# Decoder layer: causal self-attention, windowed latent cross-attention and ternary feed-forward

A Trainium2 kernel in raw Bass, and a series of changes to it. Each change is traced through the code, then its result is given.

The kernel makes two passes over 16 tiles of 128 rows. The first normalises each tile, runs self-attention and stores the residual result in `x1_dram`; the second reloads it for cross-attention through compressed keys and a feed-forward with ternary weights. `sweep` drives each pass as a software pipeline from step -2 to step 19, with the middle steps in a runtime loop, so that one step of an engine handles several tiles at different stages. Most per-tile SBUF buffers have two slots picked by tile parity `p`, and PSUM is divided into `bank[0]` to `bank[3]` and the four banks of `quad`. Every order between engines comes from explicit semaphores, most of them raised once per tile and waited for as a tile count.

## The inputs

The reference program's inputs, by name, type and shape:

~~~text
x: float32 [32, 64, 256]
ctx_2048: float32 [32, 64, 256]
itok_BxS_0_1023: int32 [32, 64]
L0_attn_weight_qkv: float32 [768, 256]
L0_attn_weight_out: float32 [256, 256]
L0_xattn_W_kvc: float32 [256, 64]
L0_xattn_W_dq: float32 [256, 96]
L0_xattn_W_uq: float32 [96, 2048]
L0_xattn_W_qr: float32 [96, 1024]
L0_xattn_W_uk: float32 [64, 2048]
L0_xattn_W_kr: float32 [64, 64]
L0_xattn_W_uv: float32 [64, 2048]
L0_xattn_W_o: float32 [2048, 256]
L0_ffn_weight: float32 [256, 256]
L0_ffn_bias: float32 [256]
~~~

## The kernel

This version passes the check below. Parts that the changes do not touch are left out, as marked.

~~~python
from contextlib import ExitStack
import numpy as np
import concourse.bass as bass
from concourse import mybir
P = 128
E = 256
KT = E // P
NT = 16
L, N = 32, 64
H = 16
DH = 16
NPT = P // L
BPT = P // N
HP = H // 2
KVC, QC, R, HD = 64, 96, 64, 128
LOOKBACK = 8
NEG = -1e30
LN_EPS = 1e-5
Q_EPS = 1e-8
QB = 127.0
ROUND = 12582912.0
SELF_SCALE = DH ** -0.5
CROSS_SCALE = float(np.float32(1.0) / np.sqrt(HD + R).astype(np.float32))
ALU = mybir.AluOpType
ACT = mybir.ActivationFunctionType
AX = mybir.AxisListType
# ... lines 27 to 29 left out
def need(eng, sem, count):
    if not isinstance(count, int) or count > 0:
        eng.wait_ge(sem, count)
def live(t):
    return not isinstance(t, int) or 0 <= t < NT
def upto(t):
    return min(t, NT) if isinstance(t, int) else t
def nth(t, p):
    return 8 * (t - p + 2)
def sweep(eng, step, first):
    for i in range(-2, 2 * first):
        step(i, i % 2)
    with eng.Fori(first, NT // 2 - 1) as j:
        for p in range(2):
            step(2 * j + p, p)
    for i in range(NT - 2, NT + 4):
        step(i, i % 2)
def decoder_layer(nc, x, ctx_t, seg, w_qkv_t, w_out_t, w_kvc, w_kvc_t, w_dq, w_uq_t, w_qr,
                  w_uk_t, w_kr, w_uv_t, w_o, w_ff, b_ff, ident_c, causal_c, parity_c,
                  cos_c, sin_c, kidx_c, x1_dram, out):
    with ExitStack() as ctx:
        def sb(name, shape, dt=F32):
            return ctx.enter_context(nc.sbuf_tensor(name, shape, dt))
        def sem(name):
            return ctx.enter_context(nc.semaphore(name))
        bank = [ctx.enter_context(nc.psum_tensor(f"bank{i}", [P, 512], F32)) for i in range(4)]
        quad = ctx.enter_context(nc.psum_tensor("quad", [P, 4, 512], F32))
# ... lines 57 to 70 left out
        window4 = window[:, :, :].rearrange("p t (b k) -> p t b k", b=BPT)
        wqkv = sb("wqkv", [P, KT, 3 * E])
        wout = sb("wout", [P, KT, E])
        wk = sb("wk", [P, KT, KVC + R])
# ... lines 75 to 101 left out
        xh = sb("xh", [P, 2, E])
        xt = sb("xt", [P, 2, KT, P])
        qt = sb("qt", [P, 2, 2, P])
        kx = sb("kx", [P, 2, 2, 2, P])
# ... lines 106 to 151 left out
        pe_begun, dve_begun = sem("pe_begun"), sem("dve_begun")
        ident_b_made, seg_made, window_steps, ternary_steps, products_ps, products = (sem(s) for s in (
            "ident_b_made", "seg_made", "window_steps", "ternary_steps", "products_ps", "products"))
        x_in = [sem(f"x_in{p}") for p in range(2)]
        x1_out = [sem(f"x1_out{p}") for p in range(2)]
# ... lines 157 to 159 left out
        a_stat, a_mean, a_var, a_rstd, a_xh = (sem(s) for s in ("a_stat", "a_mean", "a_var", "a_rstd", "a_xh"))
        a_xt_ps, a_xt, a_qk_ps, a_qk, a_v_ps, a_v = (sem(s) for s in (
            "a_xt_ps", "a_xt", "a_qk_ps", "a_qk", "a_v_ps", "a_v"))
        a_s_ps, a_masked, a_max, a_diff, a_exp, a_sum, a_rec, a_norm, a_pt = (sem(s) for s in (
            "a_s_ps", "a_masked", "a_max", "a_diff", "a_exp", "a_sum", "a_rec", "a_norm", "a_pt"))
# ... lines 165 to 182 left out
        out_rows = out.rearrange("(t b) n e -> t (b n) e", b=BPT)
        a_t = bank[0][:, 0:E].rearrange("p (k t) -> p k t", k=KT)
        a_qkp = bank[1][:, :].rearrange("p (f t) -> p f t", f=4)
        a_vp = bank[2][:, 0:E]
        a_y = bank[3][:, 0:E]
        heads = quad[:, :, 0:P].rearrange("p n (g j l) -> p n g j l", g=KT, j=2)
# ... lines 189 to 199 left out
        def add_rope(eng, p, g, done):
            for s in range(2):
                own = rows[1 - s]
                eng.tensor_tensor(q_heads[p][own, s, 4 * g:4 * g + 4, :], q_rope[own, 4 * g:4 * g + 4, :],
                                  q_sw[own, 4 * g:4 * g + 4, :], ALU.add).then_inc(done, 1)
        product_kinds = [("ternary", 0), ("gamma", 0), ("keys", 0)] + [("queries", g) for g in range(4)] + [("values", g) for g in range(4)]
        product_turns = {NT - 1: range(0, 6), NT: (6,), NT + 3: range(7, 11)}
        block = ctx.enter_context(nc.Block())
        @block.sync
        def _(eng):
            def load_x(t, p):
                need(eng, a_stat, t - 1)
                eng.dma_start(xall[:, t, :], x_cols[t]).then_inc(x_in[p], 16)
            load_x(0, 0)
            load_x(1, 1)
            eng.dma_start(parity[:, :], parity_c).then_inc(in_masks, 16)
            eng.dma_start(causal[:, :], causal_c).then_inc(in_masks, 16)
            eng.dma_start(wout[:, :, :], w_out_t.rearrange("(k p) f -> p k f", p=P)).then_inc(in_wout, 16)
            eng.dma_start(seg_i[:, :, :], seg).then_inc(in_window, 16)
            eng.dma_start(kidx[:, :], kidx_c).then_inc(in_window, 16)
            eng.dma_start(wff[:, :, :], w_ff.rearrange("(k p) f -> p k f", p=P)).then_inc(in_ffn_w, 16)
            eng.dma_start(bias_b[:, :], b_ff.to_broadcast([P, E])).then_inc(in_ffn_w, 16)
            def load_cross_weights():
                eng.dma_start(cos_t[:, :], cos_c).then_inc(in_cross_w, 16)
                eng.dma_start(sin_t[:, :], sin_c).then_inc(in_cross_w, 16)
                eng.dma_start(wk[:, :, 0:KVC], w_kvc.rearrange("(k p) c -> p k c", p=P)).then_inc(in_cross_w, 16)
                w_qr_pairs = w_qr.rearrange("q (h s r) -> s q h r", h=HP, s=2)
                for s in range(2):
                    eng.dma_start(wq_rope[:, :, R * (1 - s):R * (2 - s)], w_qr_pairs[s]).then_inc(in_cross_w, 16)
                for dst, src in ((wkvc_t, w_kvc_t), (wkr, w_kr)):
                    eng.dma_start(dst[:, :], src).then_inc(in_cross_w, 16)
                eng.dma_start(wdq[:, :, :], w_dq.rearrange("(k p) c -> p k c", p=P)).then_inc(in_cross_w, 16)
                for dst, src in ((wuq_t[:, :, :], w_uq_t), (wuk_t, w_uk_t), (wuv_t, w_uv_t), (wo, w_o)):
                    eng.dma_start(dst, src).then_inc(in_cross_w, 16)
            def store_x1(t, p):
                eng.wait_ge(a_x1, t + 1)
                eng.dma_start(x1_cols[t], x1[:, p, :]).then_inc(x1_out[p], 16)
            def step_a(i, p):
                if live(i + 2) and not (isinstance(i, int) and i < 0):
                    load_x(i + 2, p)
                if isinstance(i, int) and i == 1:
                    load_cross_weights()
                if live(i - 2):
                    store_x1(i - 2, p)
            sweep(eng, step_a, 2)
            for p in range(2):
                eng.wait_ge(x1_out[p], 16 * NT // 2)
            def load_b(t, p):
                need(eng, b_stat, t - 1)
                eng.dma_start(xall[:, t, :], x1_rows[t]).then_inc(x1_in[p], 16)
                need(eng, b_kvn_ps, t - 1)
                eng.dma_start(ctxt[:, p, :, :], ctx_t[t].rearrange("p (k t) -> p k t", k=KT)).then_inc(ctx_in[p], 16)
            def store_out(t, p):
                eng.wait_ge(c_out, t + 1)
                eng.dma_start(out_rows[t], res[:, p, :]).then_inc(out_done[p], 16)
            def swap_halves(t):
                eng.wait_ge(b_q_out, 4 * t + 2)
                for to, half in halves:
                    eng.dma_start(q_sw[to, :, :], q_rope[half, :, :]).then_inc(q_swapped, 16)
            def step_b(i, p):
                if live(i + 2):
                    load_b(i + 2, p)
                if live(i + 1):
                    swap_halves(i + 1)
                if live(i - 3):
                    store_out(i - 3, 1 - p)
            sweep(eng, step_b, 3)
            for p in range(2):
                eng.wait_ge(out_done[p], 16 * NT // 2)
# ... lines 269 to 274 left out
            def inverse_root(t, p, mean, mvt, vet, var, rt, done):
                eng.wait_ge(mean, t + 1)
                eng.tensor_tensor(vet[:, p, :], mvt[:, p, 1:2], ln_eps[:, :], ALU.add).then_inc(var, 1)
                eng.wait_ge(var, t + 1)
                eng.tensor_tensor(rt[:, p, :], vet[:, p, :], neg_half[:, :], ALU.pow).then_inc(done, 1)
# ... lines 280 to 293 left out
            def step_a(i, p):
                if live(i):
                    submax(i, p, L, a_max, a_exp, a_diff)
                if live(i + 2):
                    inverse_root(i + 2, p, a_mean, mv, ve, a_var, rstd, a_rstd)
                if live(i):
                    normalise(i, p, L, a_rec, a_pt, 1, a_norm)
                if isinstance(i, int) and i == NT:
                    eng.wait_ge(seg_made, 1)
                    eng.tensor_tensor(window4, kidx[:, None, None, :].to_broadcast([P, NT, BPT, N]),
                                      seg_f[:, :, :, None].to_broadcast([P, NT, BPT, N]), ALU.subtract).then_inc(window_steps, 1)
            sweep(eng, step_a, 2)
            def biased(t, p):
                eng.wait_ge(c_x2, t + 1)
                need(eng, c_out, t - 1)
                eng.tensor_tensor(x2b[:, p, :], x2[:, p, :], bias_b[:, :], ALU.add).then_inc(c_x2b, 1)
            def add_feed_forward(t, p):
                eng.wait_ge(c_ffs, t + 1)
                eng.wait_ge(c_x2b, t + 1)
                if live(t - 2):
                    eng.wait_ge(out_done[p], nth(t - 2, p))
                eng.tensor_tensor(res[:, p, :], ffs[:, p, :], x2b[:, p, :], ALU.add).then_inc(c_out, 1)
            def inverse_rms(t, p):
                need(eng, c_xq, t - 1)
                eng.wait_ge(c_vq, t + 1)
                eng.tensor_tensor(rq[:, p, :], vq[:, p, :], neg_half[:, :], ALU.pow).then_inc(c_rq, 1)
# ... lines 320 to 345 left out
        def _(eng):
            eng.dma_start(ident[:, :], ident_c).then_inc(in_ident, 16)
            for k in range(KT):
                eng.dma_start(wqkv[:, k, :], w_qkv_t[k * P:(k + 1) * P, :]).then_inc(in_wqkv, 16)
            eng.wait_ge(fills, 1)
            eng.activation(table_loaded[:, :], ones[:, 0:1], ACT.Exp)
            def x_t(t, p, made, used, done, src):
                eng.wait_ge(made, t + 1)
                need(eng, used, t - 1)
                eng.activation(xt[:, p, :, :], src, ACT.Copy).then_inc(done, 1)
            def even_heads_out(t, p):
                eng.wait_ge(a_o_ps, t + 1)
                need(eng, a_o, t - 1)
                eng.activation(ot_even[:, p, :].rearrange("p (g n l) -> p n g l", g=KT, n=NPT), heads[:, :, :, 0, :], ACT.Copy,
                               scale=parity[:, 0:1]).then_inc(a_o_even, 1)
            def exps(t, p, width, scale, diff, normed, done):
                eng.wait_ge(diff, t + 1)
                need(eng, normed, t - 1)
                eng.activation(pe[:, p, 0:H * width], sd[:, p, 0:H * width], ACT.Exp, scale=scale).then_inc(done, 1)
            def queries_keys(t, p):
                eng.wait_ge(a_qk_ps, t + 1)
                need(eng, a_s_ps, t - 1)
                if isinstance(t, int) and t == 0:
                    eng.wait_ge(in_masks, 32)
                eng.activation(qt[:, p, :, :], a_qkp[:, 0:2, :], ACT.Copy)
                for j in range(2):
                    last = eng.activation(kx[:, p, :, j, :], a_qkp[:, 2:4, :], ACT.Copy, scale=parity[:, j:j + 1])
                last.then_inc(a_qk, 1)
            def values(t, p):
                eng.wait_ge(a_v_ps, t + 1)
                need(eng, a_o_ps, t - 1)
                eng.activation(vs[:, p, :], a_vp, ACT.Copy).then_inc(a_v, 1)
            def step_a(i, p):
                if live(i):
                    exps(i, p, L, SELF_SCALE, a_diff, a_norm, a_exp)
                if live(i - 1):
                    even_heads_out(i - 1, 1 - p)
                if live(i + 1):
                    queries_keys(i + 1, 1 - p)
                    values(i + 1, 1 - p)
                if live(i + 2):
                    x_t(i + 2, p, a_xt_ps, a_v_ps, a_xt, a_t)
                if isinstance(i, int):
                    if i == 1:
                        eng.wait_ge(in_ident, 16)
                        eng.activation(ident_b[:, :], ident[:, :], ACT.Copy).then_inc(ident_b_made, 1)
                    for n in product_turns.get(i, ()):
                        product_out(n)
            def product_out(n):
                eng.wait_ge(products_ps, n + 1)
                src = bank[n % 3]
                kind, g = product_kinds[n]
                if kind == "ternary":
                    out_t, src = wff_t[:, :, :], src[:, 0:E].bitcast(BF16).rearrange("p (k n) -> p k n", k=KT)
                elif kind == "gamma":
                    out_t, src = gamma_b[:, :], src[:, 0:E]
                elif kind == "keys":
                    out_t, src = wk[:, :, KVC:KVC + R], src[:, 0:KT * R].rearrange("p (k r) -> p k r", k=KT)
                elif kind == "queries":
                    out_t, src = wq_latent[:, 2 * g:2 * g + 2, :].rearrange("q h c -> q (h c)"), src[0:QC, 0:4 * KVC]
                else:
                    out_t, src = wvo[:, 2 * g:2 * g + 2, :].rearrange("q h c -> q (h c)"), src[:, :]
                eng.activation(out_t, src, ACT.Copy).then_inc(products, 1)
            sweep(eng, step_a, 2)
            def keys_out(t, p):
                eng.wait_ge(b_k_ps, t + 1)
                need(eng, b_st_ps, t - 1)
                need(eng, b_k, t)
                eng.activation(kall[:, p, 0, :], b_kp, ACT.Copy)
                for to, half in halves[2:]:
                    last = eng.activation(k_sw[to, :], b_kp[half, :], ACT.Copy)
                last.then_inc(b_k_out, 1)
            def keys_turned(t, p):
                eng.wait_ge(b_k, t + 1)
                for s in range(2):
                    last = eng.activation(kall[rows[s], p, 1, :], kall[rows[1 - s], p, 0, :], ACT.Copy)
                last.then_inc(b_k_turned, 1)
            def keys_rows(t, p):
                eng.wait_ge(b_kvn_ps, t + 1)
                need(eng, b_c_ps, t - 1)
                eng.activation(kvn[:, p, :], b_kvnp, ACT.Copy).then_inc(b_kvn, 1)
            def scores_t(t, p):
                eng.wait_ge(b_st_ps, t + 1)
                need(eng, b_s_ps, t - 1)
                eng.activation(st[:, p, :].rearrange("p (h s q) -> p s h q", h=HP, s=2),
                               quad[:, 0:2, :].rearrange("p s (h q) -> p s h q", h=HP), ACT.Copy).then_inc(b_st, 1)
            def p_t(t, p, s):
                eng.wait_ge(b_pt_ps, 2 * t + s + 1)
                need(eng, b_c_ps, t - 1)
                eng.activation(pt[:, p, 512 * s:512 * s + 512], quad[:, s, :], ACT.Copy).then_inc(b_pt, 1)
            def q_c(t, p):
                eng.wait_ge(b_qc_ps, t + 1)
                need(eng, b_q_ps, 4 * (t - 1))
                eng.activation(qct[:, p, :], b_qcp, ACT.Copy).then_inc(b_qc, 1)
            def contexts(t, p):
                eng.wait_ge(b_c_ps, t + 1)
                need(eng, b_y_ps, t - 1)
                eng.activation(ctxo[:, p, :, :].rearrange("p h (b q) -> p b h q", b=BPT),
                               quad[:, 2:4, :].rearrange("p b (h q) -> p b h q", h=HP), ACT.Copy).then_inc(b_c, 1)
            def queries_rope_out(t, p, g):
                eng.wait_ge(b_q_ps, 4 * t + g + 1)
                need(eng, b_st_ps, t - 1)
                need(eng, (b_q_first, b_q_second)[g], 2 * t)
                eng.activation(q_rope[:, 4 * g:4 * g + 4, :].rearrange("p h t -> p (h t)"), bank[g][:, :], ACT.Copy).then_inc(b_q_out, 1)
            def queries_latent_out(t, p, g):
                eng.wait_ge(b_q_ps, 4 * t + g + 3)
                for s in range(2):
                    last = eng.activation(q_heads[p][rows[s], s, 4 * g:4 * g + 4, :],
                                          bank[g][rows[s], :].rearrange("p (h t) -> p h t", h=4), ACT.Copy)
                last.then_inc(b_q_out, 1)
# ... lines 456 to 462 left out
            def x_q_t(t, p):
                eng.wait_ge(c_t_ps, t + 1)
                need(eng, c_y_ps, t - 1)
                eng.activation(xqt[:, p, :, :], c_tp, ACT.Copy).then_inc(c_t, 1)
            def step_b(i, p):
                first = isinstance(i, int) and i == 0
                last = isinstance(i, int) and i >= NT
                if live(i) and not first:
                    scores_t(i, p)
                if live(i + 1):
                    queries_rope_out(i + 1, 1 - p, 0)
                    queries_rope_out(i + 1, 1 - p, 1)
                if live(i - 2) and not last:
                    squares(i - 2, p)
                if first:
                    scores_t(i, p)
                if live(i + 1):
                    keys_turned(i + 1, 1 - p)
                if live(i - 1):
                    p_t(i - 1, 1 - p, 0)
                    p_t(i - 1, 1 - p, 1)
                if last and live(i - 2):
                    squares(i - 2, p)
                if live(i + 2):
                    keys_out(i + 2, p)
                    x_t(i + 2, p, b_xt_ps, b_qc_ps, b_xt, b_t)
                if live(i + 1):
                    queries_latent_out(i + 1, 1 - p, 0)
                if live(i - 1):
                    contexts(i - 1, 1 - p)
                if live(i + 2):
                    q_c(i + 2, p)
                if live(i + 1):
                    keys_rows(i + 1, 1 - p)
                    queries_latent_out(i + 1, 1 - p, 1)
                if live(i):
                    exps(i, p, N, CROSS_SCALE, b_diff, b_norm, b_exp)
                if live(i - 2):
                    x_q_t(i - 2, p)
            sweep(eng, step_b, 3)
        @block.tensor
        def _(eng):
            def transpose_x(t, p, ready, freed, free_at, dst, done):
                eng.wait_ge(ready, t + 1)
                need(eng, freed, free_at)
                for k in range(KT):
                    last = eng.transpose(dst[:, k, :], xh[:, p, k * P:(k + 1) * P], ident[:, :])
                last.then_inc(done, 1)
            def qkv(t, p):
                eng.wait_ge(a_xt, t + 1)
                need(eng, a_qk, t)
                if isinstance(t, int) and t == 0:
                    eng.wait_ge(in_wqkv, 32)
                for f in range(4):
                    for k in range(KT):
                        last = eng.matmul(a_qkp[:, f, :], wqkv[:, k, f * P:(f + 1) * P], xt[:, p, k, :],
                                          start=k == 0, stop=k == KT - 1)
                last.then_inc(a_qk_ps, 1)
                need(eng, a_v, t)
                for k in range(KT):
                    last = eng.matmul(a_vp, xt[:, p, k, :], wqkv[:, k, 2 * E:3 * E], start=k == 0, stop=k == KT - 1)
                last.then_inc(a_v_ps, 1)
            def scores_a(t, p):
                eng.wait_ge(a_qk, t + 1)
                need(eng, a_masked, t)
                need(eng, a_o, t - 1)
                eng.sem_inc(pe_begun, 1)
                for g in range(2):
                    for n in range(NPT):
                        for r in range(4):
                            last = eng.matmul(quad[32 * n:32 * n + 32, r, g * 64:g * 64 + 64],
                                              qt[32 * r:32 * r + 32, p, g, 32 * n:32 * n + 32],
                                              kx[32 * r:32 * r + 32, p, g, :, 32 * n:32 * n + 32],
                                              start=True, stop=True)
                last.then_inc(a_s_ps, 1)
            def weigh_a(t, p):
                eng.wait_ge(a_masked, upto(t + 2))
                eng.wait_ge(a_v, t + 1)
                eng.wait_ge(a_pt, t + 1)
                eng.sem_inc(pe_begun, 1)
                ptv = pt[:, p, 0:512].rearrange("p (r g c) -> p r g c", r=4, g=2)
                for g in range(2):
                    for r in range(4):
                        for n in range(NPT):
                            last = eng.matmul(quad[32 * r:32 * r + 32, n, g * 64:g * 64 + 64],
                                              vs[32 * n:32 * n + 32, p, 32 * (4 * g + r):32 * (4 * g + r) + 32],
                                              ptv[32 * n:32 * n + 32, r, g, :], start=True, stop=True)
                last.then_inc(a_o_ps, 1)
            def project_a(t, p):
                eng.wait_ge(a_o, t + 1)
                need(eng, a_x1, t)
                if isinstance(t, int) and t == 0:
                    eng.wait_ge(in_wout, 16)
                for k in range(KT):
                    last = eng.matmul(a_y, ot[:, p, k, :], wout[:, k, :], start=k == 0, stop=k == KT - 1)
                last.then_inc(a_y_ps, 1)
            def product(n):
                kind, g = product_kinds[n]
                dst = bank[n % 3]
                if n < 3:
                    eng.wait_ge((a_xt, a_qk, a_v)[n], NT)
                else:
                    eng.wait_ge(products, n - 2)
                if kind == "ternary":
                    eng.wait_ge(ident_b_made, 1)
                    eng.wait_ge(ternary_steps, 6)
                    turned = dst[:, 0:E].bitcast(BF16).rearrange("p (k n) -> p k n", k=KT)
                    for k in range(KT):
                        for m in range(KT):
                            last = eng.transpose(turned[:, k, m * P:(m + 1) * P], wff_q[:, m, k * P:(k + 1) * P], ident_b[:, :])
                elif kind == "gamma":
                    for m in range(KT):
                        last = eng.matmul(dst[:, m * P:(m + 1) * P], ones[:, :], gamma_d[:, m, :], start=True, stop=True)
                elif kind == "keys":
                    eng.wait_ge(in_cross_w, 16 * 12)
                    for k in range(KT):
                        last = eng.matmul(dst[:, k * R:(k + 1) * R], wkvc_t[:, k * P:(k + 1) * P], wkr[:, :], start=True, stop=True)
                elif kind == "queries":
                    for h in range(4):
                        last = eng.matmul(dst[0:QC, h * KVC:(h + 1) * KVC], wuq_t[:, 4 * g + h, :], wuk_t[:, 4 * g + h, :],
                                          start=True, stop=True)
                else:
                    for h in range(4):
                        c = 64 * (h % 2)
                        last = eng.matmul(dst[c:c + KVC, (h // 2) * E:(h // 2 + 1) * E], wuv_t[:, 4 * g + h, :], wo[:, 4 * g + h, :],
                                          start=True, stop=True)
                last.then_inc(products_ps, 1)
            def step_a(i, p):
                if live(i):
                    scores_a(i, p)
                if live(i - 2):
                    project_a(i - 2, p)
                if live(i - 1):
                    weigh_a(i - 1, 1 - p)
                if live(i + 1):
                    qkv(i + 1, 1 - p)
                if live(i + 2):
                    transpose_x(i + 2, p, a_xh, a_xt, i + 2, a_t, a_xt_ps)
                if isinstance(i, int):
                    for n in product_turns.get(i, ()):
                        product(n)
            eng.wait_ge(in_ident, 16)
            sweep(eng, step_a, 2)
            def keys(t, p):
                eng.wait_ge(ctx_in[p], nth(t, p))
                need(eng, b_kvn, t - 1)
                need(eng, c_ffs, t - 4)
                for k in range(KT):
                    last = eng.matmul(b_kp, wk[:, k, :], ctxt[:, p, k, :], start=k == 0, stop=k == KT - 1)
                last.then_inc(b_k_ps, 1)
            def key_rows(t, p):
                eng.wait_ge(b_k_out, upto(t + 2))
                need(eng, c_ffs, t - 3)
                for k in range(KT):
                    last = eng.matmul(b_kvnp, ctxt[:, p, k, :], wk[:, k, 0:KVC], start=k == 0, stop=k == KT - 1)
                last.then_inc(b_kvn_ps, 1)
            def q_c(t, p):
                eng.wait_ge(b_xt, t + 1)
                for k in range(KT):
                    last = eng.matmul(b_qcp, wdq[:, k, :], xt[:, p, k, :], start=k == 0, stop=k == KT - 1)
                last.then_inc(b_qc_ps, 1)
            def queries(t, p, kind, groups):
                w = (wq_rope, wq_latent)[kind]
                eng.wait_ge(b_qc, t + 1)
                for g in groups:
                    need(eng, b_q_out, 4 * t + 2 * kind + g - 1)
                    for h in range(4):
                        last = eng.matmul(bank[g][:, h * P:(h + 1) * P], w[:, 4 * g + h, :], qct[:, p, :],
                                          start=True, stop=True)
                    last.then_inc(b_q_ps, 1)
            def scores_b(t, p):
                eng.wait_ge(b_q_out, 4 * t + 4)
                eng.wait_ge(b_q_first, 2 * t + 2)
                eng.wait_ge(b_q_second, 2 * t + 2)
                eng.wait_ge(b_k_turned, t + 1)
                need(eng, b_pt, 2 * (t - 1))
                eng.sem_inc(pe_begun, 1)
                for s in range(2):
                    for b in range(BPT):
                        last = eng.matmul(quad[64 * b:64 * b + 64, s, :].rearrange("p (h q) -> p h q", h=HP),
                                          kall[:, p, s, 64 * b:64 * b + 64], q_heads[p][:, s, :, 64 * b:64 * b + 64],
                                          start=True, stop=True)
                last.then_inc(b_st_ps, 1)
            def turn_scores(t, p):
                eng.wait_ge(b_st, t + 1)
                need(eng, b_c, t - 1)
                for h in range(HP):
                    last = eng.transpose(quad[:, 2 + h // 4, h % 4 * P:(h % 4 + 1) * P], st[:, p, h * P:(h + 1) * P], ident[:, :])
                last.then_inc(b_s_ps, 1)
            def turn_p(t, p, s):
                eng.wait_ge(b_norm, t + 1)
                eng.wait_ge(b_st, upto(t + 2))
                for h in range(4):
                    last = eng.transpose(quad[:, s, h * P:(h + 1) * P], pn[:, p, (4 * s + h) * P:(4 * s + h + 1) * P],
                                         ident[:, :])
                last.then_inc(b_pt_ps, 1)
            def weigh_b(t, p):
                eng.wait_ge(b_kvn, t + 1)
                eng.wait_ge(b_pt, 2 * t + 2)
                eng.wait_ge(b_masked, upto(t + 2))
                eng.sem_inc(pe_begun, 1)
                pv = pt[:, p, :].rearrange("p (h s q) -> p h s q", h=HP, s=2)
                for s in range(2):
                    for b in range(BPT):
                        rows = slice(64 * b, 64 * b + 64)
                        last = eng.matmul(quad[64 * s:64 * s + 64, 2 + b, :].rearrange("p (h q) -> p h q", h=HP),
                                          kvn[rows, p, :], pv[rows, :, s, :], start=True, stop=True)
                last.then_inc(b_c_ps, 1)
            def project_b(t, p):
                eng.wait_ge(b_c, t + 1)
                eng.wait_ge(b_qc, upto(t + 4))
                for h in range(HP):
                    last = eng.matmul(b_y, ctxo[:, p, h, :], wvo[:, h, :], start=h == 0, stop=h == HP - 1)
                last.then_inc(b_y_ps, 1)
            def turn_quantised(t, p):
                eng.wait_ge(b_k_out, upto(t + 5))
                eng.wait_ge(b_kvn, upto(t + 4))
                need(eng, c_ffs, t)
                eng.wait_ge(c_xq, t + 1)
                for k in range(KT):
                    last = eng.transpose(c_tp[:, k, :], xq[:, p, k * P:(k + 1) * P], ident_b[:, :])
                last.then_inc(c_t_ps, 1)
            def feed_forward(t, p):
                eng.wait_ge(c_t, t + 1)
                for k in range(KT):
                    last = eng.matmul(c_yp, xqt[:, p, k, :], wff_t[:, k, :], start=k == 0, stop=k == KT - 1)
                last.then_inc(c_y_ps, 1)
            def step_b(i, p):
                first = isinstance(i, int) and i == 0
                if live(i) and not first:
                    scores_b(i, p)
                if live(i + 1):
                    queries(i + 1, 1 - p, 0, range(2))
                if first:
                    scores_b(i, p)
                if live(i):
                    turn_scores(i, p)
                if live(i - 1):
                    turn_p(i - 1, 1 - p, 0)
                    turn_p(i - 1, 1 - p, 1)
                if live(i + 2):
                    keys(i + 2, p)
                    transpose_x(i + 2, p, b_xh, c_x2, i - 1, b_t, b_xt_ps)
                if live(i + 1):
                    queries(i + 1, 1 - p, 1, (0,))
                if live(i - 1):
                    weigh_b(i - 1, 1 - p)
                if live(i + 2):
                    q_c(i + 2, p)
                if live(i + 1):
                    key_rows(i + 1, 1 - p)
                    queries(i + 1, 1 - p, 1, (1,))
                late = isinstance(i, int) and i >= NT
                if live(i - 2) and not late:
                    turn_quantised(i - 2, p)
                if live(i - 1):
                    project_b(i - 1, 1 - p)
                if live(i - 2):
                    if late:
                        turn_quantised(i - 2, p)
                    feed_forward(i - 2, p)
            eng.wait_ge(products, 11)
            sweep(eng, step_b, 3)
        @block.vector
        def _(eng):
            def setup_a(i):
                if i == 1:
                    eng.wait_ge(in_window, 32)
                    eng.tensor_copy(seg_f[:, :, :], seg_i[:, :, :]).then_inc(seg_made, 1)
                    eng.wait_ge(in_ffn_w, 32)
                    eng.tensor_reduce(gamma[:, :], wff[:, :, :], AX.X, ALU.add, apply_absolute_value=True).then_inc(ternary_steps, 1)
                    eng.wait_ge(ternary_steps, 1)
                    eng.tensor_scalar(gamma_e[:, :], gamma[:, :], 1.0 / E, Q_EPS, ALU.mult, ALU.add).then_inc(ternary_steps, 1)
                if i == 2:
                    eng.wait_ge(ternary_steps, 2)
                    eng.reciprocal(gamma_r[:, :], gamma_e[:, :]).then_inc(ternary_steps, 1)
                    eng.wait_ge(ternary_steps, 3)
                    for k in range(KT):
                        eng.tensor_scalar(wff_n[:, k, :], wff[:, k, :], gamma_r[:, k:k + 1], ROUND, ALU.mult, ALU.add)
                        last = eng.tensor_scalar(gamma_d[:, k, :], ident[:, :], gamma[:, k:k + 1], 1.0 / E, ALU.mult, ALU.mult)
                    last.then_inc(ternary_steps, 1)
                if i == 3:
                    eng.wait_ge(ternary_steps, 4)
                    eng.tensor_scalar(wff[:, :, :], wff_n[:, :, :], ROUND + 1.0, ROUND - 1.0, ALU.min, ALU.max).then_inc(ternary_steps, 1)
                    eng.wait_ge(ternary_steps, 5)
                    eng.tensor_scalar(wff_q[:, :, :], wff[:, :, :], -ROUND, None, ALU.add).then_inc(ternary_steps, 1)
                if i == NT + 1:
# ... lines 750 to 755 left out
            def statistics(t, p, src, arrived, count, stt, mvt, done, mean, normed):
                if arrived is not None:
                    eng.wait_ge(arrived, count)
                eng.bn_stats(stt[:, p, :], src).then_inc(done, 1)
                eng.wait_ge(done, t + 1)
                eng.sem_inc(dve_begun, 1)
                eng.bn_aggr(mvt[:, p, :], stt[:, p, :]).then_inc(mean, 1)
            def standardise(t, p, src, mvt, rt, dst, ready, used, used_at, done):
                eng.wait_ge(ready, t + 1)
                need(eng, used, used_at)
                eng.tensor_scalar(dst[:, p, :], src, mvt[:, p, 0:1], rt[:, p, :], ALU.subtract, ALU.mult).then_inc(done, 1)
            def mask_a(t, p):
                if isinstance(t, int) and t == 0:
                    eng.wait_ge(in_masks, 32)
                eng.wait_ge(a_s_ps, t + 1)
                need(eng, a_diff, t - 1)
                eng.tensor_tensor(sm[:, p, 0:512].rearrange("p (r g m) -> p r g m", r=4, g=4),
                                  quad[:, :, 0:P].rearrange("p r (g m) -> p r g m", g=4),
                                  causal[:, None, None, :].to_broadcast([P, 4, 4, L]), ALU.add).then_inc(a_masked, 1)
            def row_max(t, p, width, masked, done):
                eng.wait_ge(masked, t + 1)
                eng.tensor_reduce(mx[:, p, :], sm[:, p, 0:H * width].rearrange("p (h k) -> p h k", h=H),
                                  AX.X, ALU.max).then_inc(done, 1)
            def row_sum(t, p, width, exped, summed, done):
                eng.wait_ge(exped, t + 1)
                eng.tensor_reduce(rs[:, p, :], pe[:, p, 0:H * width].rearrange("p (h k) -> p h k", h=H),
                                  AX.X, ALU.add).then_inc(summed, 1)
                eng.wait_ge(summed, t + 1)
                eng.reciprocal(ri[:, p, :], rs[:, p, :]).then_inc(done, 1)
            def turn_p(t, p):
                eng.wait_ge(a_norm, t + 1)
                need(eng, a_o_ps, t - 1)
                eng.transpose(pt[:, p, 0:512], pn[:, p, 0:512]).then_inc(a_pt, 1)
            def residual_a(t, p):
                eng.wait_ge(a_y_ps, t + 1)
                if live(t - 2):
                    eng.wait_ge(x1_out[p], nth(t - 2, p))
                eng.tensor_tensor(x1[:, p, :], a_y, xall[:, t, :], ALU.add).then_inc(a_x1, 1)
            def merge_heads(t, p):
                eng.wait_ge(a_o_even, t + 1)
                need(eng, a_y_ps, t - 1)
                for g in range(KT):
                    last = eng.scalar_tensor_tensor(ot[:, p, g, :].rearrange("p (n l) -> p n l", n=NPT), heads[:, :, g, 1, :],
                                                    parity[:, 1:2], ot_even[:, p, g * P:(g + 1) * P].rearrange("p (n l) -> p n l", n=NPT),
                                                    ALU.mult, ALU.add)
                last.then_inc(a_o, 1)
            def step_a(i, p):
                if live(i):
                    mask_a(i, p)
                    row_max(i, p, L, a_masked, a_max)
                if live(i + 2):
                    statistics(i + 2, p, xall[:, i + 2, :], x_in[p], nth(i + 2, p), stat, mv, a_stat, a_mean, a_xh)
                if live(i - 2):
                    residual_a(i - 2, p)
                if live(i):
                    row_sum(i, p, L, a_exp, a_sum, a_rec)
                if live(i + 2):
                    standardise(i + 2, p, xall[:, i + 2, :], mv, rstd, xh, a_rstd, a_xt_ps, i + 1, a_xh)
                if live(i - 1):
                    merge_heads(i - 1, 1 - p)
                if live(i):
                    turn_p(i, p)
                if isinstance(i, int):
                    setup_a(i)
            eng.wait_ge(fills, 3)
            sweep(eng, step_a, 2)
            def mask_b(t, p):
                if isinstance(t, int) and t == 0:
                    eng.wait_ge(window_steps, 4)
                eng.wait_ge(b_s_ps, t + 1)
                need(eng, b_diff, t - 1)
                eng.tensor_tensor(sm[:, p, :].rearrange("p (h k) -> p h k", h=HP),
                                  quad[:, 2:4, :].rearrange("p s (h k) -> p (s h) k", h=4),
                                  window[:, t, None, :].to_broadcast([P, HP, P]), ALU.add).then_inc(b_masked, 1)
            def rope_keys(t, p):
                eng.wait_ge(b_k_out, t + 1)
                for part, table in ((kall[KVC:, p, 0, :], cos_t), (k_sw[KVC:, :], sin_t)):
                    part = part.rearrange("p (b k) -> p b k", b=BPT)
                    last = eng.tensor_tensor(part, part, table[KVC:, None, :].to_broadcast([R, BPT, N]), ALU.mult)
# ... lines 835 to 837 left out
            def rope_queries(t, g):
                for part, table in ((q_rope[:, 4 * g:4 * g + 4, :], cos_t), (q_sw[:, 4 * g:4 * g + 4, :], sin_t)):
                    part = part.rearrange("p h (b q) -> p (h b) q", b=BPT)
                    last = eng.tensor_tensor(part, part, table[:, None, :].to_broadcast([P, HP, N]), ALU.mult)
                last.then_inc(b_q_parts, 1)
            def residual_b(t, p):
                eng.wait_ge(b_y_ps, t + 1)
                need(eng, c_x2b, t - 1)
                eng.tensor_tensor(x2[:, p, :], b_y, xall[:, t, :], ALU.add).then_inc(c_x2, 1)
            def largest(t, p):
                eng.wait_ge(c_h, t + 1)
                eng.tensor_reduce(mh[:, p, :], h3[:, p, :], AX.X, ALU.max, apply_absolute_value=True).then_inc(c_mh, 1)
# ... lines 850 to 867 left out
            def finish(t, p):
                eng.wait_ge(c_y_ps, t + 1)
                need(eng, c_out, t - 1)
                if isinstance(t, int) and t == 0:
                    eng.wait_ge(products, 2)
                eng.scalar_tensor_tensor(ffs[:, p, :], c_yp, xs[:, p, :], gamma_b[:, :], ALU.mult, ALU.mult).then_inc(c_ffs, 1)
            def step_b(i, p):
# ... lines 875 to 902 left out
def shape_constants():
# ... lines 904 to 908 left out
    return {
# ... lines 910 to 914 left out
        "kidx_c": np.tile(np.arange(N, dtype=np.float32), (P, 1)),
    }
def kernel(x, ctx_2048, itok_BxS_0_1023, L0_attn_weight_qkv, L0_attn_weight_out, L0_xattn_W_kvc, L0_xattn_W_dq,
# ... lines 918 to 922 left out
    a = {
        "x": lay(x),
        "ctx_t": lay(np.asarray(ctx_2048).reshape(NT, P, KT, P).transpose(0, 3, 2, 1).reshape(NT, P, KT * P)),
        "seg": lay(np.tile(np.asarray(itok_BxS_0_1023).reshape(NT, BPT, N).transpose(2, 0, 1), (2, 1, 1))),
# ... lines 927 to 942 left out
    args = {n: nc.dram_tensor(n, v.shape, mybir.dt.from_np(v.dtype), kind="ExternalInput").ap() for n, v in a.items()}
    x1_dram = nc.dram_tensor("x1_dram", (L, N, E), F32, kind="Internal").ap()
    out = nc.dram_tensor("out", (L, N, E), F32, kind="ExternalOutput").ap()
# ... lines 946 to 948 left out
~~~

## The check

Each version is built for the chip and then run in the instruction-level simulator with its race detector on. The run must end, and the outputs must be finite and agree with the reference within bounds. A version can fail by a data race (a PSUM bank conflict among them), a semaphore race, a deadlock, NaN or inf, wrong values, a read of memory that it has not written, or a refusal by the build. The simulator fills memory that was never written with NaN and refuses most reads of bytes that still belong to an earlier tile.

## Change 1, to the kernel above

~~~diff
--- before.py
+++ after.py
@@ -239,8 +239,8 @@
                     load_x(i + 2, p)
                 if isinstance(i, int) and i == 1:
                     load_cross_weights()
-                if live(i - 2):
-                    store_x1(i - 2, p)
+                if live(i - 3):
+                    store_x1(i - 3, 1 - p)
             sweep(eng, step_a, 2)
             for p in range(2):
                 eng.wait_ge(x1_out[p], 16 * NT // 2)
@@ -508,20 +508,21 @@
                 for k in range(KT):
                     last = eng.transpose(dst[:, k, :], xh[:, p, k * P:(k + 1) * P], ident[:, :])
                 last.then_inc(done, 1)
-            def qkv(t, p):
+            def values(t, p):
                 eng.wait_ge(a_xt, t + 1)
-                need(eng, a_qk, t)
+                need(eng, a_v, t)
                 if isinstance(t, int) and t == 0:
                     eng.wait_ge(in_wqkv, 32)
+                for k in range(KT):
+                    last = eng.matmul(a_vp, xt[:, p, k, :], wqkv[:, k, 2 * E:3 * E], start=k == 0, stop=k == KT - 1)
+                last.then_inc(a_v_ps, 1)
+            def queries_keys(t, p):
+                need(eng, a_qk, t)
                 for f in range(4):
                     for k in range(KT):
                         last = eng.matmul(a_qkp[:, f, :], wqkv[:, k, f * P:(f + 1) * P], xt[:, p, k, :],
                                           start=k == 0, stop=k == KT - 1)
                 last.then_inc(a_qk_ps, 1)
-                need(eng, a_v, t)
-                for k in range(KT):
-                    last = eng.matmul(a_vp, xt[:, p, k, :], wqkv[:, k, 2 * E:3 * E], start=k == 0, stop=k == KT - 1)
-                last.then_inc(a_v_ps, 1)
             def scores_a(t, p):
                 eng.wait_ge(a_qk, t + 1)
                 need(eng, a_masked, t)
@@ -590,14 +591,16 @@
             def step_a(i, p):
                 if live(i):
                     scores_a(i, p)
+                if live(i + 1):
+                    values(i + 1, 1 - p)
+                if live(i - 1):
+                    weigh_a(i - 1, 1 - p)
+                if live(i + 1):
+                    queries_keys(i + 1, 1 - p)
+                if live(i + 2):
+                    transpose_x(i + 2, p, a_xh, a_xt, i + 2, a_t, a_xt_ps)
                 if live(i - 2):
                     project_a(i - 2, p)
-                if live(i - 1):
-                    weigh_a(i - 1, 1 - p)
-                if live(i + 1):
-                    qkv(i + 1, 1 - p)
-                if live(i + 2):
-                    transpose_x(i + 2, p, a_xh, a_xt, i + 2, a_t, a_xt_ps)
                 if isinstance(i, int):
                     for n in product_turns.get(i, ()):
                         product(n)
@@ -800,13 +803,13 @@
                                                     ALU.mult, ALU.add)
                 last.then_inc(a_o, 1)
             def step_a(i, p):
+                if live(i - 3):
+                    residual_a(i - 3, 1 - p)
                 if live(i):
                     mask_a(i, p)
                     row_max(i, p, L, a_masked, a_max)
                 if live(i + 2):
                     statistics(i + 2, p, xall[:, i + 2, :], x_in[p], nth(i + 2, p), stat, mv, a_stat, a_mean, a_xh)
-                if live(i - 2):
-                    residual_a(i - 2, p)
                 if live(i):
                     row_sum(i, p, L, a_exp, a_sum, a_rec)
                 if live(i + 2):
~~~

The change splits `qkv` into `values` and then `queries_keys` on the tensor engine, moves `project_a` behind `transpose_x` in its step, and runs `residual_a` and `store_x1` one step later. Two things are to be checked: whether `queries_keys` has finished reading an `xt` slot before `x_t`, which waits on `a_v_ps`, refills it, and whether `a_y` and each `x1` slot are released before they are rewritten.

`x_t` for tile t refills `xt[:, p]`, last used by tile t - 2, after waiting for `a_v_ps` >= t - 1. On the tensor engine `values` now raises `a_v_ps` before `queries_keys` reads the same slot, so that count misses the second reader. The scalar engine's own order covers it: in step i, `queries_keys(i + 1, 1 - p)` waits for `a_qk_ps` >= i + 2 before `x_t(i + 2, p, ...)` is reached, and tile i was counted at i + 1.

`project_a` for tile t rewrites `a_y` after `need(eng, a_x1, t)`, raised once `residual_a` has read tile t - 1. At vector step i, `residual_a(i - 3, 1 - p)` needs `project_a` of tensor step i - 1, behind `transpose_x`. From the vector engine that step needs only work of vector step i - 1 or earlier, `standardise` for tile i + 1 included, so no circle forms. For `x1`, `nth(t - 2, p)` is 8(t - p): 16 for tile 2, one whole store. `store_x1(i - 3, 1 - p)` keeps tile and slot parity matched and reaches tile 15 at step 18, inside the sweep.

Verdict: it passes the check.

Result: the version passed the check.

## Change 2, to the kernel above

~~~diff
--- before.py
+++ after.py
@@ -486,15 +486,15 @@
                 if live(i + 2):
                     keys_out(i + 2, p)
                     x_t(i + 2, p, b_xt_ps, b_qc_ps, b_xt, b_t)
-                if live(i + 1):
-                    queries_latent_out(i + 1, 1 - p, 0)
                 if live(i - 1):
                     contexts(i - 1, 1 - p)
+                if live(i + 1):
+                    queries_latent_out(i + 1, 1 - p, 0)
+                    queries_latent_out(i + 1, 1 - p, 1)
                 if live(i + 2):
                     q_c(i + 2, p)
                 if live(i + 1):
                     keys_rows(i + 1, 1 - p)
-                    queries_latent_out(i + 1, 1 - p, 1)
                 if live(i):
                     exps(i, p, N, CROSS_SCALE, b_diff, b_norm, b_exp)
                 if live(i - 2):
@@ -621,10 +621,10 @@
                 for k in range(KT):
                     last = eng.matmul(b_qcp, wdq[:, k, :], xt[:, p, k, :], start=k == 0, stop=k == KT - 1)
                 last.then_inc(b_qc_ps, 1)
-            def queries(t, p, kind, groups):
+            def queries(t, p, kind):
                 w = (wq_rope, wq_latent)[kind]
                 eng.wait_ge(b_qc, t + 1)
-                for g in groups:
+                for g in range(2):
                     need(eng, b_q_out, 4 * t + 2 * kind + g - 1)
                     for h in range(4):
                         last = eng.matmul(bank[g][:, h * P:(h + 1) * P], w[:, 4 * g + h, :], qct[:, p, :],
@@ -692,7 +692,7 @@
                 if live(i) and not first:
                     scores_b(i, p)
                 if live(i + 1):
-                    queries(i + 1, 1 - p, 0, range(2))
+                    queries(i + 1, 1 - p, 0)
                 if first:
                     scores_b(i, p)
                 if live(i):
@@ -703,15 +703,14 @@
                 if live(i + 2):
                     keys(i + 2, p)
                     transpose_x(i + 2, p, b_xh, c_x2, i - 1, b_t, b_xt_ps)
-                if live(i + 1):
-                    queries(i + 1, 1 - p, 1, (0,))
                 if live(i - 1):
                     weigh_b(i - 1, 1 - p)
+                if live(i + 1):
+                    queries(i + 1, 1 - p, 1)
                 if live(i + 2):
                     q_c(i + 2, p)
                 if live(i + 1):
                     key_rows(i + 1, 1 - p)
-                    queries(i + 1, 1 - p, 1, (1,))
                 late = isinstance(i, int) and i >= NT
                 if live(i - 2) and not late:
                     turn_quantised(i - 2, p)
~~~

The change issues both latent query groups together after `weigh_b` on the tensor engine, and evacuates both together after `contexts` on the scalar engine. Two things are to be checked: whether the `b_q_out` and `b_q_ps` counts still match the group held in `bank[0]` and `bank[1]` at each write and read, and whether `weigh_b` and `contexts` can complete without waiting on latent queries now issued after them.

For each tile the tensor engine raises `b_q_ps` four times: rope groups 0 and 1, then latent groups 0 and 1. The scalar engine evacuates in that order, at counts 4t + 1 to 4t + 4, and raises `b_q_out` likewise. `need(eng, b_q_out, 4 * t + 2 * kind + g - 1)` gives 4t - 1 and 4t before the rope writes, which are the latent evacuations of tile t - 1. It gives 4t + 1 and 4t + 2 before the latent writes, which are the rope evacuations of tile t. Each pair names `bank[0]`, then `bank[1]`. The moved calls leave both sequences unchanged, so the counts match.

`weigh_b(i - 1, 1 - p)` waits for `b_kvn` >= i, from scalar step i - 2; for `b_pt` >= 2i, from `p_t`, still ahead of the moved calls; and for `b_masked` >= i + 1, from `mask_b`, which follows `turn_scores(i, p)`. `contexts` waits for `b_c_ps` >= i and `b_y_ps` >= i - 2. None of these counts latent queries of tile i + 1. Those in turn need `b_qc` >= i + 2, from scalar step i - 1, and rope evacuations issued earlier in step i. No circle closes.

Verdict: it passes the check.

Result: the version passed the check.

## Change 3, on top of change 1

~~~diff
--- before.py
+++ after.py
@@ -381,10 +381,10 @@
                 if live(i - 1):
                     even_heads_out(i - 1, 1 - p)
                 if live(i + 1):
+                    values(i + 1, 1 - p)
                     queries_keys(i + 1, 1 - p)
-                    values(i + 1, 1 - p)
-                if live(i + 2):
-                    x_t(i + 2, p, a_xt_ps, a_v_ps, a_xt, a_t)
+                if live(i + 2):
+                    x_t(i + 2, p, a_xt_ps, a_qk_ps, a_xt, a_t)
                 if isinstance(i, int):
                     if i == 1:
                         eng.wait_ge(in_ident, 16)
~~~

The change makes the scalar engine evacuate `values` before `queries_keys`, and makes `x_t` wait on `a_qk_ps` instead of `a_v_ps`. Two things are to be checked: whether `a_qk_ps` at `t - 1` implies that every matmul reading the old `xt` slot has finished, and whether `values`, with its wait on `a_o_ps`, can always complete before `queries_keys` without closing a cycle of waits.

On the tensor engine, `values` for a tile reads `xt[:, p]` first and `queries_keys` reads it second, and the last matmul of the second raises `a_qk_ps`. The Trainium skill's page "TensorE: Matmul & The Clock Gate" states that matmuls start and complete in program order. `x_t` for tile t waits for `a_qk_ps` >= t - 1, the count that tile t - 2 reaches, so both readers of the old slot have finished by then.

In scalar step i, `values(i + 1, 1 - p)` waits for `a_v_ps` >= i + 2 and `a_o_ps` >= i. `even_heads_out(i - 1, 1 - p)`, just before it, has already waited for `a_o_ps` >= i. In tensor step i both counts are raised before `queries_keys(i + 1, 1 - p)`. There `values` needs `a_xt` >= i + 2 and `a_v` >= i + 1, from scalar step i - 1. `weigh_a` needs `a_v` >= i, from scalar step i - 2, plus `a_masked` >= i + 1 and `a_pt` >= i, from the vector engine. `mask_a(i, p)` needs `scores_a` of tile i, older counts and, for tile 0, the loads counted by `in_masks`. Nothing here waits for the scalar engine's later `queries_keys`, so the waits stay acyclic.

Verdict: it passes the check.

Result: the version passed the check.

## Change 4, on top of change 2

~~~diff
--- before.py
+++ after.py
@@ -720,7 +720,6 @@
                     if late:
                         turn_quantised(i - 2, p)
                     feed_forward(i - 2, p)
-            eng.wait_ge(products, 11)
             sweep(eng, step_b, 3)
         @block.vector
         def _(eng):
~~~

The change removes the tensor engine's wait for `products` to reach 11 before the second sweep. Two things are to be checked: whether every part of `wvo` is written before `project_b` reads it, and whether `product_out` has finished reading the last products in `bank[0]`, `bank[1]` and `bank[2]` before the second sweep's first matmuls and transposes write those banks.

`product_out` writes `wvo` for n = 7 to 10 at the end of the scalar engine's first sweep. `project_b` for tile 0 waits for `b_c` >= 1, raised by `contexts`, which stands after all four on the scalar engine's strict FIFO queue. Every part of `wvo` is therefore written before it is read.

With `dst = bank[n % 3]`, products 8, 9 and 10 occupy `bank[2]`, `bank[0]` and `bank[1]`. `queries` first writes `bank[0]` and `bank[1]` after `b_qc` >= 1, and the scalar engine's `q_c` for tile 0 follows product 10's evacuation, so those two are ordered. Neither `keys` nor `transpose_x` waits on `b_q_out`, which guards them, or on the counts that guard `quad`, and no wait on `b_k_out` stands between the two, so of `b_kp` and `b_t` one is in `bank[2]` and the other in `bank[3]`. The line that says which is left out, and both are equally unguarded. Take `b_t` in `bank[2]`: at step -2 `transpose_x` waits only for `b_xh` >= 1; `need(eng, c_x2, -3)` emits nothing, and `keys` before it waits only for `ctx_in[0]` >= 16. The tensor engine's last wait on `products`, for product 10, was for 8, which covers evacuations 0 to 7. Evacuation 8 may still be reading `bank[2]` as the transposes write it. The Trainium skill's page "PSUM — Partial Sum Buffer" states that such an overlap is a hardware error.

Verdict: it fails with a data race.

Result: the version failed with a data race.

~~~text
PsumBankConflict: PSUM bank conflict (core 0): PE WRITE(bank2) and the earlier Activation READ(bank2) both use PSUM bank 2, partitions 0-31, and nothing orders them: the earlier instruction is Activation instruction #126 and engine PE is only synchronized with Activation instructions through #125. Two engines may not access one 2048-byte PSUM bank within the same 32-partition quadrant at the same time, reads included and whether or not their bytes overlap (here partitions 0-127 on Activation and 0-127 on PE): the bank is one single-ported RAM per partition and the hardware does not arbitrate. On trn2 the NEFF runs to completion and NRT reports TRAINIUM_NC_ERROR_TYPE_PSUM_COLLISION (NRT_EXEC_COMPLETED_WITH_ERR, code 1004), a colliding read can return corrupted data and a colliding Activation or DVE write is mostly dropped; measured for every pairing of a PE write, an Activation read or write and a DVE read or write in one block, clean across quadrants and across banks. Order the two with a semaphore wait, or put them on different banks. (neuron-cc's scheduler fences such pairs, in a pass concourse does not run; Tile serializes the accesses to each PSUM bank.)
[cut]
~~~
